# A change to a kernel

A Trainium2 kernel in raw Bass for eight cores. Each change is traced through the code before it is run; then its result is given, and at the end why.

## The inputs

From the reference program:

~~~python
kernel_name = 'mk_adj_preln_d2_adj_r2_8a7747'
~~~

The reference program's inputs, by name, type and shape, before any split over the cores:

~~~text
x: float32 [1354, 128]
adj: float32 [1354, 1354]
L0_gnn_weight: float32 [128, 128]
L0_gnn_bias: float32 [128]
L1_gnn_Wq: float32 [1024, 128]
L1_gnn_Wk: float32 [1024, 128]
L1_gnn_Wv: float32 [1024, 128]
L1_gnn_Wo: float32 [128, 1024]
~~~

## The kernel

This version passes the check below. Parts that the changes do not touch are left out, as marked.

~~~python
import concourse.bass as bass
from concourse import mybir
from contextlib import ExitStack
F32 = mybir.dt.float32
F16 = mybir.dt.float16
ALU = mybir.AluOpType
ACT = mybir.ActivationFunctionType
AX_X = mybir.AxisListType.X
N, D, H = 1354, 128, 8
P = 128
CORES = 8
C = D * H
HEADS = D // CORES
EXTRA = 96
TILES = -(-N // P)
FULL = N // TILES
ROWS = FULL + 1
LASTROW = FULL * TILES
PADN = TILES * P
ROWPAD = TILES * ROWS
LEADROWS = 11
OUTROWS = 170
MINE = 182
HALF = MINE // 2
BLOCKS = [(0, HALF), (HALF, MINE - 1 - HALF)]
STREAM = (MINE - 1) * D
OBLOCKS = OUTROWS + 1
FIRST_ROWS = 36
STORES = [(0, 0, FIRST_ROWS), (0, FIRST_ROWS, BLOCKS[0][1] - FIRST_ROWS), (1, 0, BLOCKS[1][1])]
Z = 4
ZW = D // Z
LN_EPS = 1e-5
LOWEST = -3e38
MIN_NORM = 1e-15
MAX_NORM = 1.0 - 0.004
ARTANH_CLIP = 1.0 - 2.0 ** -23
ARTANH_MAX_NORM = 3.1063029
SCALE = float(D) ** -0.5
BANK = 512
PAIRS = 512
POOLW_QUIET = 520
EDGES = (0, BANK, N - BANK, N)
EXP_COLS = [(a, b - a) for a, b in zip(EDGES, EDGES[1:])]
SUMW = 339
SUM_COLS = [(c * SUMW, min(SUMW, N - c * SUMW)) for c in range(4)]
SLOTS = 3
LAST_BLOCK, EDGE = divmod(D + (HEADS - 1) * N, D)
LAST_COLS = [(max(0, g * SLOTS * D - EDGE), min(N, (g + 1) * SLOTS * D - EDGE)) for g in range(4)]
LEAST_SUM = 1e-37
EXTRA_TILES = [(0, 5), (5, 10), (10, TILES)]
VROW = H + 1
LEAD = 4
EXPS_AFTER = ((6,), (2, 5, 6))
MAXIMA_AFTER = ((4,), (1, 3, 4))
EXTRA_TURN = 3
K_ROWS = P - 2
WARM = (4, 2, 9, 8, 2, 0, 1)
LAG = 4
QUARTER = BANK // D
ROW_BANKS = [(b, QUARTER * b, min(QUARTER, TILES - QUARTER * b)) for b in range(-(-TILES // QUARTER))]
LAST_LAG = 2
QUIET = (HEADS - 1) * TILES - LEAD
OUT_ROWS = [HALF, LAST_BLOCK - HALF]
def stream_at(h):
    return LEADROWS * D + (h - 1) * N
def queries(h):
    return (0, N) if h else (N - EXTRA, EXTRA)
def order_of_maxima():
    order = [(h, s) for h in range(1, HEADS + 1) for s in range(TILES)]
    return order[:EXTRA_TURN] + [(0, 0)] + order[EXTRA_TURN:]
def max_tiles(h):
    return TILES if h else 1
def weighed_before(h):
    return len(EXTRA_TILES) + (h - 1) * TILES if h else 0
def parts_before(h):
    return len(EXTRA_TILES) + (h - 1) * 2 * TILES if h else 0
def lag_at(g):
    return max(LAST_LAG, LAG - max(0, g - QUIET + 1))
def sums_beside(h, i):
    g = (h - 1) * TILES + i
    return [(1 + n // TILES, n % TILES) for n in range(max(0, g - lag_at(g - 1)), g - lag_at(g) + 1)]
def sums_before(h):
    return 1 + (h - 1) * TILES if h else 0
def build_block(nc, x, x_mine, adj_t, adj_mine, w0_t, bias, carry, wqk, wv, wo, earlier, out):
    ctx = ExitStack()
    with ctx:
        def sb(name, shape, dt=F32):
            return ctx.enter_context(nc.sbuf_tensor(name, shape, dt))
        def ps(name, shape):
            return ctx.enter_context(nc.psum_tensor(name, shape, F32))
        def sem(name):
            return ctx.enter_context(nc.semaphore(name))
        q_split = nc.dram_tensor("q_split", (2 * H, STREAM), F16, kind="Internal").ap()
        k_split = nc.dram_tensor("k_split", (2 * H, STREAM), F16, kind="Internal").ap()
        pair_split = nc.dram_tensor("pair_split", (2 * H, STREAM // 2), F16, kind="Internal").ap()
        v_rows = nc.dram_tensor("v_rows", (STREAM, VROW), F32, kind="Internal").ap()
        o_cols = nc.dram_tensor("o_cols", (VROW, OBLOCKS * D), F32, kind="Internal").ap()
# ... lines 98 to 100 left out
        probs = [ring[:, t * N:(t + 1) * N] for t in range(TILES)]
        probs_extra = probs[TILES - 1][:, 0:TILES * EXTRA].rearrange("p (t u) -> p t u", u=EXTRA)
        ring_at = [0]
        def in_ring(words):
            ring_at[0] += words
            return ring[:, ring_at[0] - words:ring_at[0]]
# ... lines 107 to 115 left out
        stage = []
# ... lines 117 to 138 left out
        carry_sb = sb("carry_sb", [P, 2 * Z])
        v_stage = [sb(f"v_stage{k}", [P, D * VROW]) for k in range(2)]
        adj_max = sb("adj_max", [P, TILES])
        key_top = sb("key_top", [P, TILES], F16)
        top_max = sb("top_max", [P, 1])
        neg_top = sb("neg_top", [P, 1])
        row_max = sb("row_max", [P, TILES])
        top_one = sb("top_one", [1, 1])
        adj_shift = sb("adj_shift", [P, TILES])
        table_scratch = sb("table_scratch", [1, 1])
# ... lines 149 to 154 left out
        diff = [sb(f"diff{b}", [P, PAIRS]) for b in range(2)]
        q_ops = [sb(f"q_ops{b}", [P, PADN], F16) for b in range(3)]
        k_ops = [sb(f"k_ops{b}", [P, PADN], F16) for b in range(3)]
        pair_ops = [sb(f"pair_ops{b}", [K_ROWS, PAIRS], F16) for b in range(3)]
        v_sb = [sb(f"v_sb{b}", [P, TILES * VROW]) for b in range(2)]
        part_max = [sb(f"part_max{b}", [P, TILES, 2]) for b in range(2)]
        neg_max = [sb(f"neg_max{b}", [P, TILES], F16) for b in range(2)]
# ... lines 162 to 171 left out
        t_ps = ps("t_ps", [P, 3, BANK])
# ... lines 173 to 176 left out
        pair_ps = t_ps[:, 0:2, :].rearrange("p b c -> p (b c)")
# ... lines 178 to 181 left out
        x_loaded, w0_loaded, bias_loaded, w_loaded = sem("x_loaded"), sem("w0_loaded"), sem("bias_loaded"), sem("w_loaded")
        adj_loaded = [sem(f"adj_loaded{i}") for i in range(3)]
        adj_mine_loaded, mine_loaded, wo_loaded = sem("adj_mine_loaded"), sem("mine_loaded"), sem("wo_loaded")
        ident_set, pads_zeroed, pads_set, ones_set, o_pads_set = sem("ident_set"), sem("pads_zeroed"), sem("pads_set"), sem("ones_set"), sem("o_pads_set")
        stat_set, dve_step = sem("stat_set"), sem("dve_step")
        stat_ready, stat_done, scaled = sem("stat_ready"), sem("stat_done"), sem("scaled")
        rows_ready, rows_turned, rows_t_ready = sem("rows_ready"), sem("rows_turned"), sem("rows_t_ready")
        own_squared, mine_ready, mine_turned, kept_ready, blocks_ready = sem("own_squared"), sem("mine_ready"), sem("mine_turned"), sem("kept_ready"), sem("blocks_ready")
        w0_ready, mx_ready, mx_squared, dots_ready = sem("w0_ready"), sem("mx_ready"), sem("mx_squared"), sem("dots_ready")
        xt_ready, xt_last, sup_ready, support_ready = sem("xt_ready"), sem("xt_last"), sem("sup_ready"), sem("support_ready")
        adj_max_ready, top_turned, top_found, top_spread, adj_shift_ready = sem("adj_max_ready"), sem("top_turned"), sem("top_found"), sem("top_spread"), sem("adj_shift_ready")
        top_max_ready, key_top_ready, key_top_placed, row_max_ready, wpair_ready, table_loaded, ones_placed = sem("top_max_ready"), sem("key_top_ready"), sem("key_top_placed"), sem("row_max_ready"), sem("wpair_ready"), sem("table_loaded"), sem("ones_placed")
        e_ready = sem("e_ready")
        proj_done, high_done, low_done = sem("proj_done"), sem("high_done"), sem("low_done")
        qk_stored = [sem(f"qk_stored{i}") for i in range(len(STORES))]
        v_stored = [sem(f"v_stored{i}") for i in range(len(STORES))]
        ops_loaded = [sem(f"ops_loaded{b}") for b in range(3)]
        v_loaded = [sem(f"v_loaded{b}") for b in range(2)]
        neg_max_placed = [sem(f"neg_max_placed{b}") for b in range(2)]
        diff_ready, relu_ready = sem("diff_ready"), sem("relu_ready")
        singles_ready, singles_maxed = sem("singles_ready"), sem("singles_maxed")
        evens_ready, pairs_maxed = sem("evens_ready"), sem("pairs_maxed")
        neg_max_ready = sem("neg_max_ready")
        shifted_ready, exp_done = sem("shifted_ready"), sem("exp_done")
# ... lines 206 to 209 left out
        edge_placed, edge_added, last_turned, last_placed = sem("edge_placed"), sem("edge_added"), sem("last_turned"), sem("last_placed")
        o_turned, o_t_low, o_t_high, y_ready, y_added, out_stored = sem("o_turned"), sem("o_t_low"), sem("o_t_high"), sem("y_ready"), sem("y_added"), sem("out_stored")
        block = ctx.enter_context(nc.Block())
        def ops_of(h):
            return 6 * 16 * (h // 3 + 1)
        def placed_of(h):
            return 32 * (h // 2 + 1) - (16 if h % 2 == 0 else 0)
        def stored_of(h):
            return 64 * (h // 2 + 1) - (48 if h % 2 == 0 else 0)
        def after_tile(h, i):
            ahead, s = h + 1 + (i + LEAD) // TILES, (i + LEAD) % TILES
            return (ahead, s) if ahead <= HEADS else None
        def max_ps(m):
            first = m <= TILES
            return max_banks[m % 2 if first else 0], 2 if first or m == TILES + 1 else 1
        def pool_queries(h, i):
            return EDGES[2] if after_tile(h, i) else POOLW_QUIET
        def tile_before(h, i):
            g = (h - 1) * TILES + i - 1
            return (1 + g // TILES, g % TILES) if g >= 0 else None
        def pairs_beside(h, i):
            before = tile_before(h, i)
            return after_tile(*before) if before else None
        def sided_before(h, i):
            return max(0, (h - 1) * TILES + i - QUIET)
        MAXIMA = order_of_maxima()
        TURN = {tile: m for m, tile in enumerate(MAXIMA)}
        FIRST_MAXIMA = MAXIMA[:1 + TILES + LEAD]
        @block.sync
        def _(sp):
# ... lines 240 to 247 left out
            for i, (t0, t1) in enumerate(((0, 4), (4, 8), (8, TILES))):
                sp.dma_start(adj[:, t0:t1, :], adj_t.rearrange("(p t) n -> p t n", t=TILES)[:, t0:t1, :]).then_inc(adj_loaded[i], 16)
            sp.dma_start(wo_sb[:], wo.rearrange("p (h d) -> p h d", h=H)).then_inc(wo_loaded, 16)
            sp.dma_start(earlier_sb[:], earlier).then_inc(wo_loaded, 16)
            def load_operands(h):
                b, first = h % 3, stream_at(h)
                u0, n = queries(h)
                for i in range(2):
                    part = q_split[H * i:H * (i + 1), first + u0:first + u0 + n].unsqueeze(0).to_broadcast([2, H, n])
                    sp.dma_start(q_ops[b][2 * H * i:2 * H * (i + 1), 0:n], part).then_inc(ops_loaded[b], 16)
                for ops, arr, at, n in ((pair_ops[b], pair_split, first // 2, PAIRS), (k_ops[b], k_split, first, N)):
                    for r in (0, 2 * H):
                        sp.dma_start(ops[r:r + 2 * H, 0:n], arr[:, at:at + n]).then_inc(ops_loaded[b], 16)
            def load_v(h):
                b, first = h % 2, stream_at(h)
                src = v_rows[first:first + LASTROW, :].rearrange("(p t) c -> p (t c)", t=TILES)
                sp.dma_start(v_sb[b][0:FULL, :], src).then_inc(v_loaded[b], 16)
                sp.dma_start(v_sb[b][FULL:ROWS, 0:VROW], v_rows[first + LASTROW:first + N, :]).then_inc(v_loaded[b], 16)
            def place_neg_max(h):
                b, q = h % 2, q_ops[h % 3]
                if h:
                    sp.dma_start(q[K_ROWS:K_ROWS + 1, 0:LASTROW], neg_max[b][0:FULL, :]).then_inc(neg_max_placed[b], 16)
                    sp.dma_start(q[K_ROWS:K_ROWS + 1, LASTROW:N], neg_max[b][FULL:ROWS, 0:1]).then_inc(neg_max_placed[b], 16)
                else:
                    sp.dma_start(q[K_ROWS:K_ROWS + 1, 0:EXTRA], neg_max[b][0:EXTRA, 0:1]).then_inc(neg_max_placed[b], 16)
            def store_sums(h):
                b = h % 2
                if h:
                    for c, (c0, w) in enumerate(SUM_COLS):
                        at = D + (h - 1) * N + c0
                        sp.dma_start(o_cols[:, at:at + w], o_sb[32 * c:32 * c + VROW, 0:w]).then_inc(sums_stored[b], 16)
                else:
                    sp.dma_start(o_cols[:, D - EXTRA:D], o_sb[0:VROW, 0:EXTRA]).then_inc(sums_stored[b], 16)
            v_by_row = v_rows.rearrange("(r j) c -> r (j c)", j=D)
            def store_qk(i):
                k, p0, n = STORES[i]
                r0 = BLOCKS[k][0] + p0
                for w, (arr, width) in enumerate(((q_split, D), (k_split, D), (pair_split, D // 2))):
                    sp.wait_ge(low_done, 5 * k + min(2 * w + 2, 5))
                    sp.dma_start(arr[:, r0 * width:(r0 + n) * width].rearrange("r (p j) -> p r j", j=width),
                                 stage[k][w][p0:p0 + n, :, :]).then_inc(qk_stored[i], 16)
            def store_v(i):
                k, p0, n = STORES[i]
                r0 = BLOCKS[k][0] + p0
                sp.wait_ge(high_done, 7 * (k + 1))
                sp.dma_start(v_by_row[r0:r0 + n, :], v_stage[k][p0:p0 + n, :]).then_inc(v_stored[i], 16)
            sp.wait_ge(pads_set, 3)
            for b in range(3):
                sp.dma_start(q_ops[b][K_ROWS + 1:K_ROWS + 2, 0:N], k_ops[b][K_ROWS:K_ROWS + 1, 0:N]).then_inc(ones_placed, 16)
            store_qk(0)
            sp.wait_ge(ones_placed, 3 * 16)
            sp.wait_ge(qk_stored[0], 48)
            load_operands(1)
            load_operands(0)
# ... lines 302 to 306 left out
            for i in (1, 2):
                store_qk(i)
                store_v(i)
            sp.wait_ge(key_top_ready, TILES)
            for b in range(3):
                sp.dma_start(k_ops[b][K_ROWS + 1:K_ROWS + 2, 0:LASTROW], key_top[0:FULL, :]).then_inc(key_top_placed, 16)
                sp.dma_start(k_ops[b][K_ROWS + 1:K_ROWS + 2, LASTROW:N], key_top[FULL:ROWS, 0:1]).then_inc(key_top_placed, 16)
            for h in range(2):
                sp.wait_ge(neg_max_ready, h + 1)
                place_neg_max(h)
            for i in (1, 2):
# ... lines 318 to 350 left out
        def _(pool):
            nc.gpsimd.memset(ident[:], 0.0).then_inc(ident_set, 1)
            pool.wait_ge(ident_set, 1)
            nc.gpsimd.affine_select(out=ident[:], in_=ident[:], compare_op=ALU.not_equal, fill=1.0,
                                    base=0, pattern=[[-1, P]], channel_multiplier=1).then_inc(ident_set, 1)
            pool.wait_ge(ident_set, 2)
            nc.gpsimd.memset(o_rows[0][:], 1.0).then_inc(o_pads_set, 1)
            nc.gpsimd.memset(stat[:], 1.0).then_inc(stat_set, 1)
            for k in range(2):
                nc.gpsimd.memset(v_stage[k][:], 1.0).then_inc(ones_set, 1)
            pool.wait_ge(ones_set, 2)
            nc.gpsimd.memset(ones_row[:], 1.0).then_inc(ones_set, 1)
            pool.wait_ge(ones_set, 3)
            pads = q_ops + k_ops + pair_ops + v_sb + part_max
            for buf in pads:
                nc.gpsimd.memset(buf[:], 0.0).then_inc(pads_zeroed, 1)
            pool.wait_ge(pads_zeroed, len(pads))
            for buf in k_ops:
                nc.gpsimd.memset(buf[3 * P // 4:P, 0:N], 1.0).then_inc(pads_set, 1)
            pool.wait_ge(pads_set, 3)
            nc.gpsimd.memset(o_t[:], 0.0).then_inc(o_pads_set, 1)
            pool.wait_ge(w_loaded, 32)
            nc.gpsimd.tensor_tensor(wpair_sb[:], wqk_sb[:, 1, :, 1::2], wqk_sb[:, 1, :, 0::2], ALU.subtract).then_inc(wpair_ready, 1)
            tt = nc.gpsimd.tensor_tensor
            A = slice(0, ROWS)
            for t in range(TILES):
                pool.wait_ge(adj_max_ready, t + 1)
                nc.gpsimd.tensor_scalar(key_top[A, t:t + 1], adj_max[A, t:t + 1], 2.0 / SCALE, None, ALU.mult).then_inc(key_top_ready, 1)
                pool.wait_ge(key_top_ready, t + 1)
                nc.gpsimd.tensor_scalar(adj_shift[A, t:t + 1], key_top[A, t:t + 1], -SCALE, None, ALU.mult).then_inc(adj_shift_ready, 1)
            pool.wait_ge(e_ready, TILES)
            for h in range(1, HEADS + 1):
                for t in range(TILES):
                    pool.wait_ge(exp_done, parts_before(h) + 2 * t + 1)
                    cols = slice(0, pool_queries(h, t))
                    tt(probs[t][A, cols], probs[t][A, cols], adj[A, t, cols], ALU.mult).then_inc(pool_probs, 1)
        A = slice(0, ROWS)
        M = slice(0, HALF)
        def st(name, n=TILES):
            return stat[A, at_stat[name], 0:n]
        def own(name):
            return own_stat[M, at_own[name], :]
        B = TILES + 1
        def bank_of(k, c):
            return proj_bank[c if k == 0 else c % 4]
        y2 = stat[A, at_stat["x2"], TILES:B]
        k_bias = stat[A, at_stat["a"], TILES:B]
        @block.scalar
        def _(act):
            asked = [0]
            def answer(dst, src, func):
                asked[0] += 1
                act.wait_ge(stat_ready, asked[0])
                nc.scalar.activation(dst, src, func).then_inc(stat_done, 1)
            def load_table(func):
                act.wait_ge(ones_set, 3)
                nc.scalar.activation(table_scratch[:], ones_row[0:1, 0:1], func).then_inc(table_loaded, 1)
            def exp_adj(t):
                act.wait_ge(adj_shift_ready, t + 1)
                nc.scalar.activation(adj[A, t, :], adj[A, t, :], ACT.Exp, bias=adj_shift[A, t:t + 1], scale=2.0).then_inc(e_ready, 1)
# ... lines 411 to 444 left out
            for z in range(1, Z):
                nc.scalar.activation(block_t[:, z, :].rearrange("p (s r) -> p s r", s=2),
                                     s_ps[:, 2, 0:2 * D].rearrange("p (s r) -> p s r", r=D)[:, :, 0:HALF], ACT.Relu,
                                     scale=carry_sb[:, Z + z:Z + z + 1]).then_inc(kept_ready, 1)
            def high_part(k, c):
                n = BLOCKS[k][1]
                act.wait_ge(proj_done, 7 * k + c + 1)
                src = bank_of(k, c)[0:n, :]
                if c < 5:
                    r, w = 4 * (c % 2), c // 2
                    dst = stage[k][w][0:n, r:r + (4 if c < 4 else H), :]
                    src = src.rearrange("p (h j) -> p h j", j=D if c < 4 else D // 2)
                else:
                    dst = v_stage[k][0:n, (c - 5) * 64 * VROW:(c - 4) * 64 * VROW].rearrange("p (j k) -> p j k", k=VROW)[:, :, 0:H]
                    src = src.rearrange("p (j k) -> p j k", k=H)
                nc.scalar.activation(dst, src, ACT.Copy).then_inc(high_done, 1)
            def relu_diff(h, s):
                m = TURN[h, s]
                act.wait_ge(diff_ready, m + 1)
                if m >= 2:
                    act.wait_ge(pairs_maxed, m - 1)
                nc.scalar.activation(diff[m % 2][:], max_ps(m)[0][0], ACT.Relu).then_inc(relu_ready, 1)
            act.wait_ge(ones_set, 2)
            exps = [0]
            def next_exp():
                if exps[0] < TILES:
                    exp_adj(exps[0])
                    exps[0] += 1
# ... lines 473 to 477 left out
            def copy_sums(h):
                act.wait_ge(tile_summed, sums_before(h + 1))
                if h >= 1:
                    act.wait_ge(sums_stored[(h - 1) % 2], stored_of(h - 1))
                nc.scalar.activation(o_sb[:], o_ps[:, 0:SUMW], ACT.Copy).then_inc(sums_copied, 1)
            def copy_turned(i):
                act.wait_ge(o_pads_set, 2)
                act.wait_ge(wo_loaded, 32)
                act.wait_ge(o_turned, i + 1)
                n, at = OUT_ROWS[i], LEADROWS + i * HALF
                nc.scalar.activation(o_t[:, :, at:at + n], turn_ps[:, :, 0:n], ACT.Copy, scale=earlier_sb[:, 1:2]).then_inc(o_t_low, 1)
            for u, (h, s) in enumerate(FIRST_MAXIMA):
# ... lines 490 to 492 left out
                if u == TILES + 1:
                    for i in range(len(STORES)):
                        act.wait_ge(qk_stored[i], 48)
                    for c, (t0, t1) in enumerate(EXTRA_TILES):
                        act.wait_ge(shifted_ready, c + 1)
                        nc.scalar.activation(probs_extra[A, t0:t1, :], t_ps[A, c, 0:(t1 - t0) * EXTRA].rearrange("p (t u) -> p t u", u=EXTRA),
                                             ACT.Exp, scale=SCALE).then_inc(exp_done, 1)
            for h in range(1, HEADS + 1):
                for i in range(TILES):
                    if h >= 2:
                        act.wait_ge(tile_summed, sums_before(h - 1) + i + 1)
                    elif i == TILES - 1:
                        act.wait_ge(tile_summed, 1)
                    if i == (LAG if h < HEADS else LAST_LAG):
                        copy_sums(h - 1)
                    act.wait_ge(shifted_ready, parts_before(h) + 2 * i + 1)
                    nc.scalar.activation(probs[i][A, 0:EDGES[2]], pair_ps[A, 0:EDGES[2]], ACT.Exp, scale=SCALE).then_inc(exp_done, 1)
                    if after_tile(h, i):
                        relu_diff(*after_tile(h, i))
                    act.wait_ge(shifted_ready, parts_before(h) + 2 * i + 2)
                    third = third_ps[(h * TILES + i) % 2][A, 0:EXP_COLS[2][1]]
                    nc.scalar.activation(third, third, ACT.Exp, scale=SCALE).then_inc(exp_done, 1)
                    if (h, i) == (HEADS, 4):
                        copy_turned(0)
            copy_turned(1)
            act.wait_ge(tile_summed, sums_before(HEADS + 1))
            act.wait_ge(edge_added, 1)
            nc.scalar.activation(o_last[:], o_ps[:, 0:SLOTS * D], ACT.Copy).then_inc(sums_copied, 1)
        @block.vector
        def _(dve):
            steps = [0]
            asked = [0]
            def link(ins):
                steps[0] += 1
                ins.then_inc(dve_step, 1)
                dve.wait_ge(dve_step, steps[0])
            def ask(ins):
                asked[0] += 1
                ins.then_inc(stat_ready, 1)
            def answered():
                dve.wait_ge(stat_done, asked[0])
# ... lines 534 to 629 left out
            def adj_maximum(t):
                dve.wait_ge(adj_loaded[t // 4], 16)
                nc.vector.reduce_max(adj_max[A, t:t + 1], adj[A, t, :], AX_X).then_inc(adj_max_ready, 1)
            tiles_maxed = [0]
            def next_maximum():
                if tiles_maxed[0] < TILES:
                    adj_maximum(tiles_maxed[0])
                    tiles_maxed[0] += 1
# ... lines 638 to 685 left out
            def low_part(k, c):
                n = BLOCKS[k][1]
                dve.wait_ge(high_done, 7 * k + c + 1)
                r, rows = 4 * (c % 2), 4 if c < 4 else H
                part = stage[k][c // 2]
                tt(part[0:n, H + r:H + r + rows, :], bank_of(k, c)[0:n, :].rearrange("p (h j) -> p h j", j=D if c < 4 else D // 2),
                   part[0:n, r:r + rows, :], ALU.subtract).then_inc(low_done, 1)
            next_maximum()
            for k in range(2):
                for c in range(5):
# ... lines 696 to 698 left out
            def single_maximum(h, s):
                m = TURN[h, s]
                dve.wait_ge(singles_ready, m + 1)
                nc.vector.reduce_max(part_max[h % 2][:, s, 1:2], max_ps(m)[0][2], AX_X).then_inc(singles_maxed, 1)
            def pair_maximum(h, s):
                m = TURN[h, s]
                dve.wait_ge(evens_ready, m + 1)
                dve.wait_ge(relu_ready, m + 1)
                nc.vector.memset(gate[:, m % 4:m % 4 + 1], 0.0)
                d = diff[m % 2][:]
                nc.vector.tensor_tensor_reduce(out=d, in0=max_ps(m)[0][1], in1=d, scale=1.0, scalar=LOWEST, op0=ALU.add, op1=ALU.max,
                                               accum_out=part_max[h % 2][:, s, 0:1]).then_inc(pairs_maxed, 1)
            def join_parts(h):
                b, n = h % 2, max_tiles(h)
                dve.wait_ge(singles_maxed, TURN[h, n - 1] + 1)
                dve.wait_ge(pairs_maxed, TURN[h, n - 1] + 1)
                if h >= 2:
                    dve.wait_ge(neg_max_placed[b], placed_of(h - 2))
                nc.vector.tensor_reduce(row_max[:, 0:n], part_max[b][:, 0:n, :], AX_X, ALU.max, negate=True).then_inc(row_max_ready, 1)
                dve.wait_ge(row_max_ready, h + 1)
                ts(neg_max[b][:, 0:n], row_max[:, 0:n], neg_top[:], None, ALU.add).then_inc(neg_max_ready, 1)
            def side_product(h, t):
                dve.wait_ge(exp_done, parts_before(h) + 2 * t + 1)
                cols = slice(POOLW_QUIET, N - BANK)
                tt(probs[t][A, cols], probs[t][A, cols], adj[A, t, cols], ALU.mult).then_inc(side_probs, 1)
            def third_product(h, t):
                dve.wait_ge(exp_done, parts_before(h) + 2 * (t + 1))
                c0, w = EXP_COLS[2]
                tt(probs[t][A, c0:c0 + w], third_ps[(h * TILES + t) % 2][A, 0:w], adj[A, t, c0:c0 + w], ALU.mult).then_inc(vec_probs, 1)
# ... lines 728 to 736 left out
            def copy_turned(i):
                dve.wait_ge(o_t_low, i + 1)
                n, at = OUT_ROWS[i], LEADROWS + i * HALF - 1
                stt(out=o_t[:, :, at:at + n], in0=turn_ps[:, :, 0:n], scalar=earlier_sb[:, 0:1], in1=o_t[:, :, at:at + n],
                    op0=ALU.mult, op1=ALU.add).then_inc(o_t_high, 1)
            def add_residual(i):
                dve.wait_ge(y_ready, i + 1)
                tt(y_rows[M, i, :], mine_x[M, i, :], y_ps[i][M, :], ALU.add).then_inc(y_added, 1)
            dve.wait_ge(pads_set, 3)
            for u, (h, s) in enumerate(FIRST_MAXIMA[:1 + TILES]):
                single_maximum(h, s)
                pair_maximum(h, s)
                next_maximum()
                if u == 3:
                    dve.wait_ge(key_top_ready, TILES)
                    nc.vector.reduce_max(top_max[A], key_top[A], AX_X).then_inc(top_max_ready, 1)
                elif u == 5:
                    dve.wait_ge(top_turned, 1)
                    nc.vector.tensor_reduce(top_one[:], adj_ps[0:1, 0:ROWS], AX_X, ALU.max, negate=True).then_inc(top_found, 1)
                elif u == 7:
                    dve.wait_ge(top_spread, 1)
                    link(nc.vector.tensor_copy(neg_top[:], adj_ps[:, P:P + 1]))
                    join_parts(0)
            join_parts(1)
            def first_lead(first, last):
                for h, s in FIRST_MAXIMA[first:last]:
                    single_maximum(h, s)
                    pair_maximum(h, s)
# ... lines 765 to 807 left out
        def _(pe):
            mm = nc.tensor.matmul
            def warm(n):
                for i in range(n):
                    mm(adj_ps, ident[:], o_rows[0][:].rearrange("p c j -> p (c j)")[:, 0:BANK], start=True, stop=True)
# ... lines 813 to 867 left out
                            ins = mm(bank[:, (z % 2) * ZW * H:(z % 2 + 1) * ZW * H], block_t[:, z, r0:r0 + n],
                                     wv_sb[:, z * ZW * H:(z + 1) * ZW * H], start=True, stop=True)
                    ins.then_inc(proj_done, 1)
            def max_queries(h, s):
                return q_ops[h % 3][0:K_ROWS, s::TILES] if h else q_ops[0][0:K_ROWS, 0:P]
            def diff_scores(h, s):
                m = TURN[h, s]
                if s == 0:
                    pe.wait_ge(ops_loaded[h % 3], ops_of(h))
                (diff_ps, _, _), ago = max_ps(m)
                if m >= ago:
                    pe.wait_ge(relu_ready, m - ago + 1)
                else:
                    pe.wait_ge(low_done, 5 * (m + 1))
                    pe.wait_ge(high_done, 7 * (m + 1))
                mm(diff_ps, max_queries(h, s), pair_ops[h % 3][:], start=True, stop=True).then_inc(diff_ready, 1)
            def single_scores(h, s):
                m = TURN[h, s]
                (_, _, single_ps), ago = max_ps(m)
                if m >= ago:
                    pe.wait_ge(singles_maxed, m - ago + 1)
                mm(single_ps, max_queries(h, s), k_ops[h % 3][0:K_ROWS, 2 * PAIRS:N], start=True, stop=True).then_inc(singles_ready, 1)
            def even_scores(h, s):
                m = TURN[h, s]
                (_, even_ps, _), ago = max_ps(m)
                if m >= ago:
                    pe.wait_ge(pairs_maxed, m - ago + 1)
                mm(even_ps, max_queries(h, s), k_ops[h % 3][0:K_ROWS, 0:2 * PAIRS:2], start=True, stop=True).then_inc(evens_ready, 1)
            def shifted_third(h, t, c):
                b = h % 2
                if t == 0 and c == 0:
                    pe.wait_ge(neg_max_placed[b], placed_of(h))
                if c == 0:
                    pe.wait_ge(exp_done, len(EXTRA_TILES) if h == 1 and t == 0 else parts_before(h) + 2 * t - 1)
                elif c == 2 and (h > 1 or t >= 2):
                    pe.wait_ge(vec_probs, weighed_before(h) + t - 1)
                c0, w = EXP_COLS[c]
                bank = third_ps[(h * TILES + t) % 2] if c == 2 else t_ps[:, c, :]
                ins = mm(bank[:, 0:w], k_ops[h % 3][:, t::TILES], q_ops[h % 3][:, c0:c0 + w], start=True, stop=True)
                if c:
                    ins.then_inc(shifted_ready, 1)
            def weighted_sum(h, t):
                b = h % 2
                if t == 0:
                    pe.wait_ge(v_loaded[b], 32 * (h // 2 + 1))
                    pe.wait_ge(sums_copied, h)
                pe.wait_ge(vec_probs, weighed_before(h) + t + 1)
                if not after_tile(h, t):
                    pe.wait_ge(side_probs, sided_before(h, t) + 1)
                pe.wait_ge(pool_probs, (h - 1) * TILES + t + 1)
                cols = [(c0, w, 0) for c0, w in SUM_COLS] if h < HEADS else [(c0, c1 - c0, 0 if c0 else EDGE) for c0, c1 in LAST_COLS]
                for c, (c0, w, at) in enumerate(cols):
                    ins = mm(o_ps[32 * c:32 * c + VROW, at:at + w], v_sb[b][0:ROWS, t * VROW:(t + 1) * VROW],
                             probs[t][0:ROWS, c0:c0 + w], start=t == 0, stop=t == TILES - 1)
                ins.then_inc(tile_summed, 1)
            def extra_scores():
                pe.wait_ge(relu_ready, 1 + TILES)
                pe.wait_ge(singles_maxed, 1 + TILES)
                pe.wait_ge(pairs_maxed, 1 + TILES)
                pe.wait_ge(low_done, 5 * len(BLOCKS))
                pe.wait_ge(high_done, 7 * len(BLOCKS))
                pe.wait_ge(neg_max_placed[0], placed_of(0))
                pe.wait_ge(key_top_placed, 3 * 32)
                for c, (t0, t1) in enumerate(EXTRA_TILES):
                    for t in range(t0, t1):
                        ins = mm(t_ps[:, c, (t - t0) * EXTRA:(t - t0 + 1) * EXTRA], k_ops[0][:, t::TILES], q_ops[0][:, 0:EXTRA],
                                 start=True, stop=True)
                    ins.then_inc(shifted_ready, 1)
            def extra_sum(c):
                if c == 0:
                    pe.wait_ge(v_loaded[0], 32)
                pe.wait_ge(vec_probs, c + 1)
                for t in range(*EXTRA_TILES[c]):
                    ins = mm(o_ps[0:VROW, 0:EXTRA], v_sb[0][0:ROWS, t * VROW:(t + 1) * VROW], probs_extra[0:ROWS, t, :],
                             start=t == 0, stop=t == TILES - 1)
                if c == len(EXTRA_TILES) - 1:
                    ins.then_inc(tile_summed, 1)
# ... lines 945 to 958 left out
                    ins = mm(y_ps[i][0:HALF, :], o_t[:, h, i * HALF:(i + 1) * HALF], wo_sb[:, h, :], start=h == 0, stop=h == H - 1)
                if last == H:
                    ins.then_inc(y_ready, 1)
            for u, (h, s) in enumerate(FIRST_MAXIMA):
                if u == len(FIRST_MAXIMA) - 1:
                    warm(WARM[5])
                    shifted_third(1, 0, 0)
# ... lines 966 to 1014 left out
def kernel(x, adj, L0_gnn_weight, L0_gnn_bias, L1_gnn_Wq, L1_gnn_Wk, L1_gnn_Wv, L1_gnn_Wo):
# ... lines 1016 to 1023 left out
    def by_head(w):
        return np.asarray(w).reshape(D, H, D).transpose(2, 1, 0)
# ... lines 1026 to 1047 left out
    args = [nc.dram_tensor(n, a.shape, F32, kind="ExternalInput").ap() for n, a in in_maps[0].items()]
    out = nc.dram_tensor("out", (OUTROWS, D), F32, kind="ExternalOutput").ap()
# ... lines 1050 to 1054 left out
~~~

## The check

Each version is built for the chip and then run in the instruction-level simulator with its race detector on. The run must end, and the outputs must be finite and agree with the reference within bounds. A version can fail by a data race, a semaphore race, a deadlock, NaN or inf, wrong values, a read of memory that it has not written, or a refusal by the build. The simulator fills memory that was never written with NaN and refuses most reads of bytes that still belong to an earlier tile.

## Change 1, to the kernel above

~~~diff
--- before.py
+++ after.py
@@ -1,3 +1,4 @@
+import struct
 import concourse.bass as bass
 from concourse import mybir
 from contextlib import ExitStack
@@ -47,13 +48,17 @@
 LAST_BLOCK, EDGE = divmod(D + (HEADS - 1) * N, D)
 LAST_COLS = [(max(0, g * SLOTS * D - EDGE), min(N, (g + 1) * SLOTS * D - EDGE)) for g in range(4)]
 LEAST_SUM = 1e-37
+TWO_ONES = struct.unpack("<f", struct.pack("<2e", 1.0, 1.0))[0]
 EXTRA_TILES = [(0, 5), (5, 10), (10, TILES)]
 VROW = H + 1
 LEAD = 4
 EXPS_AFTER = ((6,), (2, 5, 6))
 MAXIMA_AFTER = ((4,), (1, 3, 4))
 EXTRA_TURN = 3
-K_ROWS = P - 2
+GROUPS = (0, P // 2)
+SPLIT_ROWS = 4 * H
+MAX_ROWS = SPLIT_ROWS + 1
+SCORE_ROWS = SPLIT_ROWS + 2
 WARM = (4, 2, 9, 8, 2, 0, 1)
 LAG = 4
 QUARTER = BANK // D
@@ -139,10 +144,9 @@
         carry_sb = sb("carry_sb", [P, 2 * Z])
         v_stage = [sb(f"v_stage{k}", [P, D * VROW]) for k in range(2)]
         adj_max = sb("adj_max", [P, TILES])
-        key_top = sb("key_top", [P, TILES], F16)
+        key_bias = sb("key_bias", [P, TILES])
         top_max = sb("top_max", [P, 1])
         neg_top = sb("neg_top", [P, 1])
-        row_max = sb("row_max", [P, TILES])
         top_one = sb("top_one", [1, 1])
         adj_shift = sb("adj_shift", [P, TILES])
         table_scratch = sb("table_scratch", [1, 1])
@@ -155,7 +159,7 @@
         diff = [sb(f"diff{b}", [P, PAIRS]) for b in range(2)]
         q_ops = [sb(f"q_ops{b}", [P, PADN], F16) for b in range(3)]
         k_ops = [sb(f"k_ops{b}", [P, PADN], F16) for b in range(3)]
-        pair_ops = [sb(f"pair_ops{b}", [K_ROWS, PAIRS], F16) for b in range(3)]
+        pair_ops = [sb(f"pair_ops{b}", [P, PAIRS], F16) for b in range(3)]
         v_sb = [sb(f"v_sb{b}", [P, TILES * VROW]) for b in range(2)]
         part_max = [sb(f"part_max{b}", [P, TILES, 2]) for b in range(2)]
         neg_max = [sb(f"neg_max{b}", [P, TILES], F16) for b in range(2)]
@@ -182,7 +186,7 @@
         x_loaded, w0_loaded, bias_loaded, w_loaded = sem("x_loaded"), sem("w0_loaded"), sem("bias_loaded"), sem("w_loaded")
         adj_loaded = [sem(f"adj_loaded{i}") for i in range(3)]
         adj_mine_loaded, mine_loaded, wo_loaded = sem("adj_mine_loaded"), sem("mine_loaded"), sem("wo_loaded")
-        ident_set, pads_zeroed, pads_set, ones_set, o_pads_set = sem("ident_set"), sem("pads_zeroed"), sem("pads_set"), sem("ones_set"), sem("o_pads_set")
+        ident_set, pads_set, ones_set, o_pads_set = sem("ident_set"), sem("pads_set"), sem("ones_set"), sem("o_pads_set")
         stat_set, dve_step = sem("stat_set"), sem("dve_step")
         stat_ready, stat_done, scaled = sem("stat_ready"), sem("stat_done"), sem("scaled")
         rows_ready, rows_turned, rows_t_ready = sem("rows_ready"), sem("rows_turned"), sem("rows_t_ready")
@@ -190,7 +194,7 @@
         w0_ready, mx_ready, mx_squared, dots_ready = sem("w0_ready"), sem("mx_ready"), sem("mx_squared"), sem("dots_ready")
         xt_ready, xt_last, sup_ready, support_ready = sem("xt_ready"), sem("xt_last"), sem("sup_ready"), sem("support_ready")
         adj_max_ready, top_turned, top_found, top_spread, adj_shift_ready = sem("adj_max_ready"), sem("top_turned"), sem("top_found"), sem("top_spread"), sem("adj_shift_ready")
-        top_max_ready, key_top_ready, key_top_placed, row_max_ready, wpair_ready, table_loaded, ones_placed = sem("top_max_ready"), sem("key_top_ready"), sem("key_top_placed"), sem("row_max_ready"), sem("wpair_ready"), sem("table_loaded"), sem("ones_placed")
+        top_max_ready, key_bias_ready, wpair_ready, table_loaded = sem("top_max_ready"), sem("key_bias_ready"), sem("wpair_ready"), sem("table_loaded")
         e_ready = sem("e_ready")
         proj_done, high_done, low_done = sem("proj_done"), sem("high_done"), sem("low_done")
         qk_stored = [sem(f"qk_stored{i}") for i in range(len(STORES))]
@@ -210,10 +214,11 @@
         edge_placed, edge_added, last_turned, last_placed = sem("edge_placed"), sem("edge_added"), sem("last_turned"), sem("last_placed")
         o_turned, o_t_low, o_t_high, y_ready, y_added, out_stored = sem("o_turned"), sem("o_t_low"), sem("o_t_high"), sem("y_ready"), sem("y_added"), sem("out_stored")
         block = ctx.enter_context(nc.Block())
+        PADS = 3 * 5 + 4
         def ops_of(h):
-            return 6 * 16 * (h // 3 + 1)
+            return 8 * 16 * (h // 3 + 1)
         def placed_of(h):
-            return 32 * (h // 2 + 1) - (16 if h % 2 == 0 else 0)
+            return 32 * (h // 2 + 1)
         def stored_of(h):
             return 64 * (h // 2 + 1) - (48 if h % 2 == 0 else 0)
         def after_tile(h, i):
@@ -252,12 +257,14 @@
             def load_operands(h):
                 b, first = h % 3, stream_at(h)
                 u0, n = queries(h)
-                for i in range(2):
-                    part = q_split[H * i:H * (i + 1), first + u0:first + u0 + n].unsqueeze(0).to_broadcast([2, H, n])
-                    sp.dma_start(q_ops[b][2 * H * i:2 * H * (i + 1), 0:n], part).then_inc(ops_loaded[b], 16)
-                for ops, arr, at, n in ((pair_ops[b], pair_split, first // 2, PAIRS), (k_ops[b], k_split, first, N)):
-                    for r in (0, 2 * H):
-                        sp.dma_start(ops[r:r + 2 * H, 0:n], arr[:, at:at + n]).then_inc(ops_loaded[b], 16)
+                q_src = q_split[:, first + u0:first + u0 + n].unsqueeze(1).to_broadcast([2 * H, 2, n])
+                for g in GROUPS:
+                    sp.dma_start(q_ops[b][g:g + SPLIT_ROWS, 0:n], q_src).then_inc(ops_loaded[b], 16)
+                for r in (0, 2 * H):
+                    sp.dma_start(pair_ops[b][r:r + 2 * H, :], pair_split[:, first // 2:first // 2 + PAIRS]).then_inc(ops_loaded[b], 16)
+                for g in GROUPS:
+                    for r in (g, g + 2 * H):
+                        sp.dma_start(k_ops[b][r:r + 2 * H, 0:N], k_split[:, first:first + N]).then_inc(ops_loaded[b], 16)
             def load_v(h):
                 b, first = h % 2, stream_at(h)
                 src = v_rows[first:first + LASTROW, :].rearrange("(p t) c -> p (t c)", t=TILES)
@@ -265,11 +272,12 @@
                 sp.dma_start(v_sb[b][FULL:ROWS, 0:VROW], v_rows[first + LASTROW:first + N, :]).then_inc(v_loaded[b], 16)
             def place_neg_max(h):
                 b, q = h % 2, q_ops[h % 3]
-                if h:
-                    sp.dma_start(q[K_ROWS:K_ROWS + 1, 0:LASTROW], neg_max[b][0:FULL, :]).then_inc(neg_max_placed[b], 16)
-                    sp.dma_start(q[K_ROWS:K_ROWS + 1, LASTROW:N], neg_max[b][FULL:ROWS, 0:1]).then_inc(neg_max_placed[b], 16)
-                else:
-                    sp.dma_start(q[K_ROWS:K_ROWS + 1, 0:EXTRA], neg_max[b][0:EXTRA, 0:1]).then_inc(neg_max_placed[b], 16)
+                for g in GROUPS:
+                    row = slice(g + MAX_ROWS, g + SCORE_ROWS)
+                    if h:
+                        sp.dma_start(q[row, 0:ROWS * TILES], neg_max[b][0:ROWS, :]).then_inc(neg_max_placed[b], 16)
+                    else:
+                        sp.dma_start(q[row, 0:EXTRA], neg_max[b][0:EXTRA, 0:1]).then_inc(neg_max_placed[b], 16)
             def store_sums(h):
                 b = h % 2
                 if h:
@@ -291,11 +299,7 @@
                 r0 = BLOCKS[k][0] + p0
                 sp.wait_ge(high_done, 7 * (k + 1))
                 sp.dma_start(v_by_row[r0:r0 + n, :], v_stage[k][p0:p0 + n, :]).then_inc(v_stored[i], 16)
-            sp.wait_ge(pads_set, 3)
-            for b in range(3):
-                sp.dma_start(q_ops[b][K_ROWS + 1:K_ROWS + 2, 0:N], k_ops[b][K_ROWS:K_ROWS + 1, 0:N]).then_inc(ones_placed, 16)
             store_qk(0)
-            sp.wait_ge(ones_placed, 3 * 16)
             sp.wait_ge(qk_stored[0], 48)
             load_operands(1)
             load_operands(0)
@@ -307,10 +311,6 @@
             for i in (1, 2):
                 store_qk(i)
                 store_v(i)
-            sp.wait_ge(key_top_ready, TILES)
-            for b in range(3):
-                sp.dma_start(k_ops[b][K_ROWS + 1:K_ROWS + 2, 0:LASTROW], key_top[0:FULL, :]).then_inc(key_top_placed, 16)
-                sp.dma_start(k_ops[b][K_ROWS + 1:K_ROWS + 2, LASTROW:N], key_top[FULL:ROWS, 0:1]).then_inc(key_top_placed, 16)
             for h in range(2):
                 sp.wait_ge(neg_max_ready, h + 1)
                 place_neg_max(h)
@@ -361,13 +361,14 @@
             pool.wait_ge(ones_set, 2)
             nc.gpsimd.memset(ones_row[:], 1.0).then_inc(ones_set, 1)
             pool.wait_ge(ones_set, 3)
-            pads = q_ops + k_ops + pair_ops + v_sb + part_max
-            for buf in pads:
-                nc.gpsimd.memset(buf[:], 0.0).then_inc(pads_zeroed, 1)
-            pool.wait_ge(pads_zeroed, len(pads))
-            for buf in k_ops:
-                nc.gpsimd.memset(buf[3 * P // 4:P, 0:N], 1.0).then_inc(pads_set, 1)
-            pool.wait_ge(pads_set, 3)
+            pads = [buf[:, N:PADN] for buf in k_ops] + [buf[:].bitcast(F32) for buf in q_ops + pair_ops] + [buf[:] for buf in v_sb + part_max]
+            for part in pads:
+                nc.gpsimd.memset(part, 0.0).then_inc(pads_set, 1)
+            for i, g in enumerate(GROUPS):
+                pool.wait_ge(pads_set, len(pads) + 3 * i)
+                for buf in k_ops:
+                    nc.gpsimd.memset(buf[g + SPLIT_ROWS:g + 2 * SPLIT_ROWS, 0:N].bitcast(F32), TWO_ONES).then_inc(pads_set, 1)
+            pool.wait_ge(pads_set, PADS)
             nc.gpsimd.memset(o_t[:], 0.0).then_inc(o_pads_set, 1)
             pool.wait_ge(w_loaded, 32)
             nc.gpsimd.tensor_tensor(wpair_sb[:], wqk_sb[:, 1, :, 1::2], wqk_sb[:, 1, :, 0::2], ALU.subtract).then_inc(wpair_ready, 1)
@@ -375,9 +376,7 @@
             A = slice(0, ROWS)
             for t in range(TILES):
                 pool.wait_ge(adj_max_ready, t + 1)
-                nc.gpsimd.tensor_scalar(key_top[A, t:t + 1], adj_max[A, t:t + 1], 2.0 / SCALE, None, ALU.mult).then_inc(key_top_ready, 1)
-                pool.wait_ge(key_top_ready, t + 1)
-                nc.gpsimd.tensor_scalar(adj_shift[A, t:t + 1], key_top[A, t:t + 1], -SCALE, None, ALU.mult).then_inc(adj_shift_ready, 1)
+                nc.gpsimd.tensor_scalar(adj_shift[A, t:t + 1], adj_max[A, t:t + 1], -2.0, None, ALU.mult).then_inc(adj_shift_ready, 1)
             pool.wait_ge(e_ready, TILES)
             for h in range(1, HEADS + 1):
                 for t in range(TILES):
@@ -393,6 +392,12 @@
         B = TILES + 1
         def bank_of(k, c):
             return proj_bank[c if k == 0 else c % 4]
+        def high_rows(c):
+            r, n = 4 * (c % 2), 4 if c < 4 else H
+            return slice(r, r + n) if c < 2 else slice(2 * r, 2 * (r + n), 2)
+        def low_rows(c):
+            r, n = 4 * (c % 2), 4 if c < 4 else H
+            return slice(H + r, H + r + n) if c < 2 else slice(2 * r + 1, 2 * (r + n), 2)
         y2 = stat[A, at_stat["x2"], TILES:B]
         k_bias = stat[A, at_stat["a"], TILES:B]
         @block.scalar
@@ -451,8 +456,8 @@
                 act.wait_ge(proj_done, 7 * k + c + 1)
                 src = bank_of(k, c)[0:n, :]
                 if c < 5:
-                    r, w = 4 * (c % 2), c // 2
-                    dst = stage[k][w][0:n, r:r + (4 if c < 4 else H), :]
+                    w = c // 2
+                    dst = stage[k][w][0:n, high_rows(c), :]
                     src = src.rearrange("p (h j) -> p h j", j=D if c < 4 else D // 2)
                 else:
                     dst = v_stage[k][0:n, (c - 5) * 64 * VROW:(c - 4) * 64 * VROW].rearrange("p (j k) -> p j k", k=VROW)[:, :, 0:H]
@@ -493,10 +498,13 @@
                 if u == TILES + 1:
                     for i in range(len(STORES)):
                         act.wait_ge(qk_stored[i], 48)
+                    act.wait_ge(key_bias_ready, 1)
                     for c, (t0, t1) in enumerate(EXTRA_TILES):
                         act.wait_ge(shifted_ready, c + 1)
-                        nc.scalar.activation(probs_extra[A, t0:t1, :], t_ps[A, c, 0:(t1 - t0) * EXTRA].rearrange("p (t u) -> p t u", u=EXTRA),
-                                             ACT.Exp, scale=SCALE).then_inc(exp_done, 1)
+                        for t in range(t0, t1):
+                            ins = nc.scalar.activation(probs_extra[A, t, :], t_ps[A, c, (t - t0) * EXTRA:(t - t0 + 1) * EXTRA],
+                                                       ACT.Exp, bias=key_bias[A, t:t + 1], scale=SCALE)
+                        ins.then_inc(exp_done, 1)
             for h in range(1, HEADS + 1):
                 for i in range(TILES):
                     if h >= 2:
@@ -506,12 +514,13 @@
                     if i == (LAG if h < HEADS else LAST_LAG):
                         copy_sums(h - 1)
                     act.wait_ge(shifted_ready, parts_before(h) + 2 * i + 1)
-                    nc.scalar.activation(probs[i][A, 0:EDGES[2]], pair_ps[A, 0:EDGES[2]], ACT.Exp, scale=SCALE).then_inc(exp_done, 1)
+                    nc.scalar.activation(probs[i][A, 0:EDGES[2]], pair_ps[A, 0:EDGES[2]], ACT.Exp,
+                                         bias=key_bias[A, i:i + 1], scale=SCALE).then_inc(exp_done, 1)
                     if after_tile(h, i):
                         relu_diff(*after_tile(h, i))
                     act.wait_ge(shifted_ready, parts_before(h) + 2 * i + 2)
                     third = third_ps[(h * TILES + i) % 2][A, 0:EXP_COLS[2][1]]
-                    nc.scalar.activation(third, third, ACT.Exp, scale=SCALE).then_inc(exp_done, 1)
+                    nc.scalar.activation(third, third, ACT.Exp, bias=key_bias[A, i:i + 1], scale=SCALE).then_inc(exp_done, 1)
                     if (h, i) == (HEADS, 4):
                         copy_turned(0)
             copy_turned(1)
@@ -686,10 +695,9 @@
             def low_part(k, c):
                 n = BLOCKS[k][1]
                 dve.wait_ge(high_done, 7 * k + c + 1)
-                r, rows = 4 * (c % 2), 4 if c < 4 else H
                 part = stage[k][c // 2]
-                tt(part[0:n, H + r:H + r + rows, :], bank_of(k, c)[0:n, :].rearrange("p (h j) -> p h j", j=D if c < 4 else D // 2),
-                   part[0:n, r:r + rows, :], ALU.subtract).then_inc(low_done, 1)
+                tt(part[0:n, low_rows(c), :], bank_of(k, c)[0:n, :].rearrange("p (h j) -> p h j", j=D if c < 4 else D // 2),
+                   part[0:n, high_rows(c), :], ALU.subtract).then_inc(low_done, 1)
             next_maximum()
             for k in range(2):
                 for c in range(5):
@@ -714,9 +722,7 @@
                 dve.wait_ge(pairs_maxed, TURN[h, n - 1] + 1)
                 if h >= 2:
                     dve.wait_ge(neg_max_placed[b], placed_of(h - 2))
-                nc.vector.tensor_reduce(row_max[:, 0:n], part_max[b][:, 0:n, :], AX_X, ALU.max, negate=True).then_inc(row_max_ready, 1)
-                dve.wait_ge(row_max_ready, h + 1)
-                ts(neg_max[b][:, 0:n], row_max[:, 0:n], neg_top[:], None, ALU.add).then_inc(neg_max_ready, 1)
+                nc.vector.tensor_reduce(neg_max[b][:, 0:n], part_max[b][:, 0:n, :], AX_X, ALU.max, negate=True).then_inc(neg_max_ready, 1)
             def side_product(h, t):
                 dve.wait_ge(exp_done, parts_before(h) + 2 * t + 1)
                 cols = slice(POOLW_QUIET, N - BANK)
@@ -742,20 +748,20 @@
             def add_residual(i):
                 dve.wait_ge(y_ready, i + 1)
                 tt(y_rows[M, i, :], mine_x[M, i, :], y_ps[i][M, :], ALU.add).then_inc(y_added, 1)
-            dve.wait_ge(pads_set, 3)
             for u, (h, s) in enumerate(FIRST_MAXIMA[:1 + TILES]):
                 single_maximum(h, s)
                 pair_maximum(h, s)
                 next_maximum()
                 if u == 3:
-                    dve.wait_ge(key_top_ready, TILES)
-                    nc.vector.reduce_max(top_max[A], key_top[A], AX_X).then_inc(top_max_ready, 1)
+                    dve.wait_ge(adj_max_ready, TILES)
+                    nc.vector.reduce_max(top_max[A], adj_max[A], AX_X).then_inc(top_max_ready, 1)
                 elif u == 5:
                     dve.wait_ge(top_turned, 1)
                     nc.vector.tensor_reduce(top_one[:], adj_ps[0:1, 0:ROWS], AX_X, ALU.max, negate=True).then_inc(top_found, 1)
                 elif u == 7:
                     dve.wait_ge(top_spread, 1)
                     link(nc.vector.tensor_copy(neg_top[:], adj_ps[:, P:P + 1]))
+                    ts(key_bias[A], adj_max[A], neg_top[A], 2.0, ALU.add, ALU.mult).then_inc(key_bias_ready, 1)
                     join_parts(0)
             join_parts(1)
             def first_lead(first, last):
@@ -868,8 +874,9 @@
                             ins = mm(bank[:, (z % 2) * ZW * H:(z % 2 + 1) * ZW * H], block_t[:, z, r0:r0 + n],
                                      wv_sb[:, z * ZW * H:(z + 1) * ZW * H], start=True, stop=True)
                     ins.then_inc(proj_done, 1)
-            def max_queries(h, s):
-                return q_ops[h % 3][0:K_ROWS, s::TILES] if h else q_ops[0][0:K_ROWS, 0:P]
+            def max_queries(h, s, g):
+                rows = slice(g, g + MAX_ROWS)
+                return q_ops[h % 3][rows, s::TILES] if h else q_ops[0][rows, 0:P]
             def diff_scores(h, s):
                 m = TURN[h, s]
                 if s == 0:
@@ -880,19 +887,20 @@
                 else:
                     pe.wait_ge(low_done, 5 * (m + 1))
                     pe.wait_ge(high_done, 7 * (m + 1))
-                mm(diff_ps, max_queries(h, s), pair_ops[h % 3][:], start=True, stop=True).then_inc(diff_ready, 1)
+                mm(diff_ps, max_queries(h, s, GROUPS[0]), pair_ops[h % 3][0:MAX_ROWS, :], start=True, stop=True).then_inc(diff_ready, 1)
             def single_scores(h, s):
                 m = TURN[h, s]
                 (_, _, single_ps), ago = max_ps(m)
                 if m >= ago:
                     pe.wait_ge(singles_maxed, m - ago + 1)
-                mm(single_ps, max_queries(h, s), k_ops[h % 3][0:K_ROWS, 2 * PAIRS:N], start=True, stop=True).then_inc(singles_ready, 1)
+                mm(single_ps, max_queries(h, s, GROUPS[0]), k_ops[h % 3][0:MAX_ROWS, 2 * PAIRS:N], start=True, stop=True).then_inc(singles_ready, 1)
             def even_scores(h, s):
                 m = TURN[h, s]
                 (_, even_ps, _), ago = max_ps(m)
                 if m >= ago:
                     pe.wait_ge(pairs_maxed, m - ago + 1)
-                mm(even_ps, max_queries(h, s), k_ops[h % 3][0:K_ROWS, 0:2 * PAIRS:2], start=True, stop=True).then_inc(evens_ready, 1)
+                g = GROUPS[1]
+                mm(even_ps, max_queries(h, s, g), k_ops[h % 3][g:g + MAX_ROWS, 0:2 * PAIRS:2], start=True, stop=True).then_inc(evens_ready, 1)
             def shifted_third(h, t, c):
                 b = h % 2
                 if t == 0 and c == 0:
@@ -903,7 +911,8 @@
                     pe.wait_ge(vec_probs, weighed_before(h) + t - 1)
                 c0, w = EXP_COLS[c]
                 bank = third_ps[(h * TILES + t) % 2] if c == 2 else t_ps[:, c, :]
-                ins = mm(bank[:, 0:w], k_ops[h % 3][:, t::TILES], q_ops[h % 3][:, c0:c0 + w], start=True, stop=True)
+                rows = slice(GROUPS[c > 0], GROUPS[c > 0] + SCORE_ROWS)
+                ins = mm(bank[:, 0:w], k_ops[h % 3][rows, t::TILES], q_ops[h % 3][rows, c0:c0 + w], start=True, stop=True)
                 if c:
                     ins.then_inc(shifted_ready, 1)
             def weighted_sum(h, t):
@@ -927,10 +936,9 @@
                 pe.wait_ge(low_done, 5 * len(BLOCKS))
                 pe.wait_ge(high_done, 7 * len(BLOCKS))
                 pe.wait_ge(neg_max_placed[0], placed_of(0))
-                pe.wait_ge(key_top_placed, 3 * 32)
                 for c, (t0, t1) in enumerate(EXTRA_TILES):
                     for t in range(t0, t1):
-                        ins = mm(t_ps[:, c, (t - t0) * EXTRA:(t - t0 + 1) * EXTRA], k_ops[0][:, t::TILES], q_ops[0][:, 0:EXTRA],
+                        ins = mm(t_ps[:, c, (t - t0) * EXTRA:(t - t0 + 1) * EXTRA], k_ops[0][0:SCORE_ROWS, t::TILES], q_ops[0][0:SCORE_ROWS, 0:EXTRA],
                                  start=True, stop=True)
                     ins.then_inc(shifted_ready, 1)
             def extra_sum(c):
@@ -959,6 +967,7 @@
                     ins = mm(y_ps[i][0:HALF, :], o_t[:, h, i * HALF:(i + 1) * HALF], wo_sb[:, h, :], start=h == 0, stop=h == H - 1)
                 if last == H:
                     ins.then_inc(y_ready, 1)
+            pe.wait_ge(pads_set, PADS)
             for u, (h, s) in enumerate(FIRST_MAXIMA):
                 if u == len(FIRST_MAXIMA) - 1:
                     warm(WARM[5])
~~~

### Trace

1. The hunks in order.
 - Constants: `TWO_ONES` is added. `K_ROWS` gives way to `GROUPS` (0, 64), `SPLIT_ROWS` 32, `MAX_ROWS` 33 and `SCORE_ROWS` 34.
 - Buffers: `key_top` and `row_max` go, `key_bias` comes, and `pair_ops` becomes [P, 512].
 - Semaphores: `pads_zeroed`, `key_top_ready`, `key_top_placed`, `row_max_ready` and `ones_placed` go; `key_bias_ready` comes. `PADS`, `ops_of` and `placed_of` change.
 - SP: `load_operands` and `place_neg_max` change, and the ones and key_top DMAs are removed.
 - Pool: pad memsets are rewritten and `adj_shift` comes directly from `adj_max`.
 - `high_rows`/`low_rows` set the stage layout.
 - ACT: Exp takes a bias, and the extra exps run per tile.
 - DVE: top maximum, `key_bias` and `join_parts` change, and the pads wait goes.
 - PE: score matmuls use 33 or 34 rows at partition 0 or 64, with one wait on `PADS`.

2. Numbers: TILES = 11, FULL = 123, ROWS = 124, LASTROW = 1353, PADN = 1408, HEADS = 16. Pads: 3 (k tails) + 6 (q, pair) + 2 + 2 = 13. Two rounds of three ones memsets follow, at waits 13 and 16, ending at 19. `PADS = 3 * 5 + 4` is 19. Each Pool wait asks for exactly what has been issued so far, so no alternative set of increments can satisfy it.

3. Are the memsets legal and exact? `TWO_ONES` has the bits 0x3C003C00, an ordinary fp32 number whose halves are fp16 1.0. N = 1354 fp16 gives 677 words; 1408 gives 704 and 512 gives 256. Starts are word aligned. The ones cover rows 32..63 and 96..127, columns 0:1354. Column tails 1354..1407 are zeroed on all rows, disjoint from the ones.

4. Which bytes of `k_ops` does PE read? Rows 0..33 and 64..97. Rows 0..31 and 64..95 below column N are no longer memset. The k loop writes r = 0, 16, 64, 80, 16 rows each, so all of them are loaded; rows 32, 33, 96 and 97 hold ones. Nothing unwritten is left. `q_ops` and `pair_ops` are zeroed whole, so row 32 (and 96 for q) contributes zero to each product.

5. Do the split products pair up? `q_split[...].unsqueeze(1).to_broadcast([2 * H, 2, n])` puts source row r//2 in row r. q stays high 0..7, low 8..15 in the stage, so rows 2h, 2h+1 hold high h and 16+2h, 17+2h hold low h. For k, c = 2 gives high slice(0, 8, 2) and low slice(1, 8, 2); c = 3 gives slice(8, 16, 2) and slice(9, 16, 2); c = 4 (pair) gives slice(0, 16, 2) and slice(1, 16, 2). k rows are 2h high, 2h+1 low, repeated at 16. The four products are high·high, high·low, low·high and low·low, each once. The numbers match the old layout. The 3-D source against a 2-D destination has equal element counts, 16·2·n = 32·n.

6. Load counts: 2 + 2 + 4 = 8 DMAs, and `ops_of` is 128 for h = 0, 1, 2, then 256 for h = 3. Placement: two DMAs for every head, h = 0 included, so 32 for h = 0 and 64 for h = 2, as `placed_of` says. `join_parts(2)` waits for `placed_of(0)` = 32, which is all of head 0's.

7. `place_neg_max` for h ≥ 1 moves 124·11 = 1364 values into columns 0:1364 of rows 33 and 97. Element 1353 is `neg_max[123, 0]`, as before. Columns 1354..1363 receive values of zero queries, finite because `neg_max[b][:, 0:n]` is written on 128 partitions. Do the maximum matmuls read those? They take rows g..g+32, which exclude 33 and 97; score matmuls stop at column N. Neither disturbs a result.

8. SP lost `sp.wait_ge(pads_set, 3)`. Can a load of `q_ops[1]` race with its memset? Pool does `pool.wait_ge(pads_set, PADS)` before the `wpair_sb` subtraction that raises `wpair_ready`. `store_qk(0)` waits for `low_done` 5, which includes c = 4, the pair projection. That chain is low_done ← high_done ← proj_done ← the matmul on `wpair_sb`. The matmul's own wait on `wpair_ready` lies in omitted PE lines, but the diff leaves it alone and it is that semaphore's purpose. SP then waits `qk_stored[0]` 48 before loading, so memsets precede loads, v loads included.

9. DVE lost its pads wait too. `part_max` is written after `singles_ready`, which PE raises only after `pe.wait_ge(pads_set, PADS)`. The memsets are ordered before it. That PE wait hangs on nothing later: Pool reaches 19 before `w_loaded`.

10. The arithmetic of the bias. `top_max` is now over `adj_max`, and `neg_top` is minus the global maximum. `key_bias` = (adj_max + neg_top)·2. The product is exp(SCALE·(s − rowmax) + 2(adj_max − top))·exp(2adj − 2adj_max), the old quantity without an fp16 rounding of the key term. Row 33 adds 1·neg_max. The fp16 error of neg_max is common to every key of a query and cancels on normalisation. A padding key (row 123, t ≥ 1) scores 0 and has a non-positive bias if its adj row is padding zeros; its v row is zero, so the value only has to be finite.

11. Is `key_bias` ready where read? `neg_top` is completed by `link` (which waits), then `ts(...)` writes rows A and raises `key_bias_ready`. ACT waits 1 before the first extra Exp and later Exps follow in its queue. DVE at u = 7 needs no ACT work beyond u = 11, while ACT waits at u = 12. No cycle. `dve.wait_ge(adj_max_ready, TILES)` needs all 11 maxima issued by u = 3; the removed `key_top_ready` wait needed the same, so it is met. `adj_shift` reads `adj_max` after its own count.

12. `tensor_reduce` now writes fp16 from fp32 with max. A maximum selects, it does not sum, so only its final rounding is narrow. VectorE writes SBUF here, where 2-byte output is allowed. Whether the builder's precision check covers max is not shown; this leaves a residual.

13. Per-tile extra Exps: 5, 5 and 1 activations, with the increment on the last. The Trainium skill's PSUM page states the ScalarE queue is strict FIFO, so the last one's completion stands for the group. The bias is a [124, 1] fp32 operand, legal in SBUF, beside an immediate scale.

14. Row tiles: 33 or 34 rows at 0 and at 64 occupy separate halves of the array. The PSUM skill page warns that different row tiles may not write one bank at the same time. `diff_ps`, `single_ps` (group 0) and `even_ps` (group 64) are separate banks by role. `shifted_third` writes `t_ps` 0 from group 0, `t_ps` 1 and `third_ps` from group 64. `extra_scores` writes `t_ps` 1 from group 0, and `shifted_third(1, 0, 0)` waits `exp_done` 3 before group 64 touches it. Other reuse passes through relu, maxed or exp waits. The c = 0 matmul has no increment, but the TensorE skill page says concurrent matmuls end in program order, so c = 1's increment covers it.

15. Space shrinks: `key_bias` 44 bytes replaces 22 + 44, and `pair_ops` keeps its bytes per partition.

16. Weighing: no certain fault is found. The riskiest new access is the operand load into freshly memset `q_ops` without a direct pads wait, closed by `pool.wait_ge(pads_set, PADS)` ahead of `wpair_ready` and by `low_done` 5. Lesser doubts are the fp16 reduce and that unseen PE wait. The forecast is a pass.

Verdict before the run: it passes the check (chance of passing: 83 in 100).

### Result

The version passed the check. It also gave the right result on a Trainium2 chip.

## Why change 1 passed

A near version failed with a data race:

~~~text
RaceCondition: Serialization hazard (Pool instruction with Q7 core 2 writing SBUF partitions 32-47 then Pool instruction with Q7 core 0 writing SBUF partitions 32-47): the earlier instruction is Pool instruction #18 and engine Pool is only synchronized with Pool instructions through #12 when the current instruction issues; two Q7 cores both reading, or both writing, the same 16 SBUF partitions at the same time can corrupt data and hang the Pool engine (seen on trn2 hardware). Make the Pool engine wait for the earlier instruction's completion before it issues the current one.
Earlier instruction:
[cut]
~~~

From that version to this one (the hunks that bear on the fault; 5 others are left out):

~~~diff
--- before.py
+++ after.py
@@ -360,12 +362,12 @@
             nc.gpsimd.memset(ones_row[:], 1.0).then_inc(ones_set, 1)
             pool.wait_ge(ones_set, 3)
-            pads = [buf[:, N:PADN] for buf in q_ops + k_ops] + [buf[SPLIT_ROWS:MAX_ROWS, :] for buf in pair_ops]
-            pads += [buf[g + SPLIT_ROWS:g + 2 * SPLIT_ROWS, 0:N] for buf in q_ops for g in GROUPS]
-            pads += [q_ops[0][g:g + SPLIT_ROWS, EXTRA:P] for g in GROUPS] + [buf[:] for buf in v_sb + part_max]
+            pads = [buf[:, N:PADN] for buf in k_ops] + [buf[:].bitcast(F32) for buf in q_ops + pair_ops] + [buf[:] for buf in v_sb + part_max]
             for part in pads:
                 nc.gpsimd.memset(part, 0.0).then_inc(pads_set, 1)
-            for buf in k_ops:
-                for g in GROUPS:
-                    nc.gpsimd.memset(buf[g + SPLIT_ROWS:g + 2 * SPLIT_ROWS, 0:N], 1.0).then_inc(pads_set, 1)
+            for i, g in enumerate(GROUPS):
+                pool.wait_ge(pads_set, len(pads) + 3 * i)
+                for buf in k_ops:
+                    nc.gpsimd.memset(buf[g + SPLIT_ROWS:g + 2 * SPLIT_ROWS, 0:N].bitcast(F32), TWO_ONES).then_inc(pads_set, 1)
+            pool.wait_ge(pads_set, PADS)
             nc.gpsimd.memset(o_t[:], 0.0).then_inc(o_pads_set, 1)
             pool.wait_ge(w_loaded, 32)
~~~

The riskiest place is the Pool memset order. Pool cores are counted from the operand's start partition. A memset starting at 0 has core 2 write partitions 32-47, and one starting at 32 has core 0 write them, even if the columns differ. The message gives the rule: two cores may not both write the same 16 partitions unless Pool waits for the earlier instruction. The GPSIMD skill page adds that consecutive Pool instructions are no barrier between cores.

Here all 13 pads start at partition 0, so each core keeps its own partitions. `pool.wait_ge(pads_set, len(pads) + 3 * i)` asks for 13 before the memsets starting at 32, and 16 before those starting at 96. `pool.wait_ge(pads_set, PADS)` asks for 19 before `o_t` is set.

The near version ran six tail memsets from partition 0, then `buf[SPLIT_ROWS:MAX_ROWS, :]` of `pair_ops` from 32, with no wait between. Pool was synchronized only through #12 and the earlier instruction was #18, a gap of six. The pair is likely the last tail memset and the first `pair_ops` memset, though the message printed here does not name the buffers. In the kernel before the change, `pool.wait_ge(pads_zeroed, len(pads))` stood before the memsets starting at 96.

The trace in hindsight. The forecast was right. Step 2 counted the Pool waits (13, 16, 19) correctly but only as semaphore sums, and step 3 checked byte disjointness. Neither asked which Q7 core serves partitions 32-47, so the main risk stayed unnamed and step 16 ranked the `q_ops` load first. Steps 4 to 8 did the real work on layout, loads and ordering. Step 8 rested partly on the unseen PE wait for `wpair_ready`, and step 14 on the unprinted `max_banks`. The result settles step 12's doubt about the builder accepting the fp16 maximum. The stated chip run gave the right result.

To carry over. When Pool memsets are cut into parts with different start partitions, work out which Q7 core writes each group of 16 partitions, and look for a Pool wait wherever that core changes, even when the columns are disjoint.
